# A change to a kernel

A Trainium2 kernel in raw Bass. Each change is traced through the code before it is run; then its result is given, and at the end why.

## The inputs

From the reference program:

~~~python
kernel_name = 'mk_perceiver_d4_seqx_r8_11f6d2'
~~~

The reference program's inputs, by name, type and shape:

~~~text
x: float32 [64, 32, 128]
ctx_1024: float32 [64, 257, 128]
mask_1xSxS2_ff0: float32 [1, 32, 257]
mask_BxS2_ik0: int32 [64, 257]
L0_xattn_kernel_q: float32 [1, 1, 128, 128]
L0_xattn_kernel_k: float32 [1, 1, 128, 128]
L0_xattn_kernel_v: float32 [1, 1, 128, 128]
L0_xattn_bias_q: float32 [128]
L0_xattn_bias_k: float32 [128]
L0_xattn_bias_v: float32 [128]
L0_attn_Wqkv: float32 [128, 384]
L0_attn_Wproj: float32 [128, 128]
L0_attn_cascade_w: float32 [15]
L0_ffn_centroids: float32 [8, 128]
L0_ffn_ln_g: float32 [8, 128]
L0_ffn_ln_b: float32 [8, 128]
L0_ffn_w1: float32 [8, 512, 128]
L0_ffn_b1: float32 [8, 512]
L0_ffn_w2: float32 [8, 128, 512]
L0_ffn_b2: float32 [8, 128]
L1_xattn_Wq: float32 [128, 1024]
L1_xattn_bq: float32 [1024]
L1_xattn_Wk: float32 [128, 1024]
L1_xattn_bk: float32 [1024]
L1_xattn_Wv: float32 [128, 1024]
L1_xattn_bv: float32 [1024]
L1_xattn_Wo: float32 [1024, 128]
L1_xattn_bo: float32 [128]
L1_attn_Wq: float32 [1024, 128]
L1_attn_Wk: float32 [1024, 128]
L1_attn_Wv: float32 [1024, 128]
L1_attn_Wa: float32 [1024, 128]
L1_attn_ba: float32 [1024]
L1_attn_Wb: float32 [16, 128]
L1_attn_bb: float32 [16]
L1_attn_Wg: float32 [16, 128]
L1_attn_bg: float32 [16]
L1_attn_WaR: float32 [1024, 128]
L1_attn_baR: float32 [1024]
L1_attn_Wo: float32 [128, 1024]
L1_attn_ln_w: float32 [128]
L1_attn_ln_b: float32 [128]
L1_ffn_weight: float32 [128, 128]
L1_ffn_bias: float32 [128]
L2_xattn_q_w: float32 [128, 128]
L2_xattn_q_b: float32 [128]
L2_xattn_k_w: float32 [128, 128]
L2_xattn_k_b: float32 [128]
L2_xattn_v_w: float32 [128, 128]
L2_xattn_v_b: float32 [128]
L2_attn_wq: float32 [128, 16, 64]
L2_attn_bq: float32 [16, 64]
L2_attn_wk: float32 [128, 16, 64]
L2_attn_bk: float32 [16, 64]
L2_attn_wv: float32 [128, 16, 64]
L2_attn_bv: float32 [16, 64]
L2_attn_wo: float32 [16, 64, 128]
L2_attn_bo: float32 [128]
L2_ffn_gate_w: float32 [16, 128]
L2_ffn_Wg: float32 [16, 512, 128]
L2_ffn_Wu: float32 [16, 512, 128]
L2_ffn_Wd: float32 [16, 128, 512]
L2_ffn_Sg: float32 [256, 128]
L2_ffn_Su: float32 [256, 128]
L2_ffn_Sd: float32 [128, 256]
L3_xattn_Wq: float32 [128, 128]
L3_xattn_bq: float32 [128]
L3_xattn_Aq: float32 [16, 128]
L3_xattn_Bq: float32 [128, 16]
L3_xattn_Wf: float32 [256, 128]
L3_xattn_bf: float32 [256]
L3_xattn_Af: float32 [16, 128]
L3_xattn_Bf: float32 [256, 16]
L3_xattn_Wp: float32 [128, 128]
L3_xattn_bp: float32 [128]
L3_xattn_Ap: float32 [16, 128]
L3_xattn_Bp: float32 [128, 16]
L3_attn_Wq: float32 [128, 128]
L3_attn_Wk: float32 [128, 128]
L3_attn_Wv: float32 [128, 128]
L3_attn_Wo: float32 [128, 128]
L3_ffn_Ws: float32 [8, 128]
L3_ffn_bs: float32 [8]
L3_ffn_W1: float32 [8, 128, 128]
L3_ffn_b1: float32 [8, 128]
L3_ffn_W2: float32 [8, 128, 128]
L3_ffn_b2: float32 [8, 128]
~~~

## The kernel

This version passes the check below. Parts that the changes do not touch are left out, as marked.

~~~python
from contextlib import ExitStack
import concourse.bass as bass
import numpy as np
from concourse import mybir
PHASES = (0, 1, 2, 3, 4, 5, 6, 7, 8, 9, 10, 11)
F32 = mybir.dt.float32
BF16 = mybir.dt.bfloat16
I32 = mybir.dt.int32
ALU = mybir.AluOpType
ACT = mybir.ActivationFunctionType
AX = mybir.AxisListType
ds = bass.ds
B, T, D = 64, 32, 128
N = B * T
S2 = 257
KC, NKC = 86, 3
SP2 = KC * NKC
H = 16
CH = 512
NCH = N // CH
TB = 128 // T
GROUPS, STRIP = B // 4, 9
# ... lines 23 to 74 left out
class Core:
    def __init__(self, nc, ctx, arr, out):
        self.nc, self.ctx, self.arr, self.out = nc, ctx, arr, out
# ... lines 78 to 100 left out
class Norm:
# ... lines 102 to 121 left out
    def sync(self, sp):
        k = self.k
        if self.arrivals:
            consts_in, chunk_in = self.arrivals
            sp.dma_start(k.c[:], k.arr["consts"]).then_inc(consts_in, 16)
            for c in range(NCH):
                sp.dma_start(k.X[:, c * CH:(c + 1) * CH], k.arr["xT"][:, c * CH:(c + 1) * CH]).then_inc(chunk_in[c], 16)
        if self.weights:
            for tile, name in self.weights[1]:
                sp.dma_start(tile, k.arr[name]).then_inc(self.weights[0], 16)
# ... lines 132 to 225 left out
def l0_xattn(k):
    nc, ph, nm = k.nc, ExitStack(), "l0x_"
    s = {n: k.sem(nm + n) for n in ("pad", "bias", "q_mm", "q", "kp_mm", "kp", "v_mm", "v0", "v", "sc_mm", "sc",
                                    "turned", "o_mm", "x")}
    ctx_in = [k.sem(nm + f"ctx{j}") for j in range(2)]
    groups, width, third = B // 4, STRIP * 32, STRIP // 3
    with ph:
# ... lines 233 to 236 left out
        mask = k.sb(nm + "mask", [128, S2], ctx=ph)
        q = k.sb(nm + "q", [128, N], ctx=ph)
        ctxT = k.sb(nm + "ctxT", [128, 2, 4, width], ctx=ph)
        kp = k.sb(nm + "kp", [128, 4, SP2], ctx=ph)
# ... lines 241 to 245 left out
        weights = loads(k, "l0x_", ((wq[:], "L0_xattn_kernel_q"), (wk[:], "L0_xattn_kernel_k"),
                                         (wv[:], "L0_xattn_kernel_v"), (bcol[:], "l0x_bcol"), (bv[:], "l0x_bv"),
                                         (mask[:], "l0x_mask")))
# ... lines 249 to 251 left out
        def _(sp):
            norm.sync(sp)
            for g in range(groups):
                if g >= 2:
                    sp.wait_ge(s["v_mm"], 3 * (g - 1))
                sp.dma_start(ctxT[:, g % 2, :, :SP2],
                             k.arr["ctxT"][:, g * 4 * SP2:(g + 1) * 4 * SP2].rearrange("p (c m) -> p c m", c=4)
                             ).then_inc(ctx_in[g % 2], 16)
        @block.tensor
        def _(pe):
            norm.tensor(pe)
            def keys(g, c):
# ... lines 264 to 268 left out
                nc.tensor.matmul(kp_ps[:, :SP2], wk[:], ctxT[:, g % 2, c, :SP2], start=True, stop=True
                                 ).then_inc(s["kp_mm"], 1)
            def values(g, m):
# ... lines 272 to 276 left out
                for j in range(third):
                    at = (m * third + j) * 32
                    for c in range(4):
                        mm = nc.tensor.matmul(v_ps[t % 2][32 * c:32 * c + 32, j * D:(j + 1) * D],
                                              ctxT[:, g % 2, c, at:at + 32], wv[:], start=True, stop=True)
                mm.then_inc(s["v_mm"], 1)
            def score(g):
                pe.wait_ge(s["kp"], 4 * g + 4)
                if g > 0:
                    pe.wait_ge(s["sc"], g)
                for c in range(4):
                    at = (4 * g + c) * T
                    mm = nc.tensor.matmul(sc_ps[32 * c:32 * c + 32, :S2], q[:, at:at + T], kp[:, c, :S2], start=True,
                                          stop=True)
                mm.then_inc(s["sc_mm"], 1)
            def merge(g):
# ... lines 293 to 296 left out
                for j in range(STRIP):
                    for c in range(4):
                        r = slice(32 * c, 32 * c + 32)
# ... lines 300 to 306 left out
            for g in range(groups):
                keys(g, 0)
                values(g, 0)
                keys(g, 1)
                values(g, 1)
                keys(g, 2)
# ... lines 313 to 316 left out
                keys(g, 3)
                values(g, 2)
                score(g)
            merge(groups - 1)
        @block.scalar
        def _(act):
            norm.scalar(act)
            def take_keys(g, c):
# ... lines 325 to 327 left out
                nc.scalar.activation(kp[:, c, :], kp_ps[:, :SP2], ACT.Relu, bias=bcol[:, 1:2]).then_inc(s["kp"], 1)
# ... lines 329 to 346 left out
        def _(dve):
            norm.vector(dve)
            def take_values(g, m):
                t = 3 * g + m
                dve.wait_ge(s["v_mm"], t + 1)
# ... lines 352 to 356 left out
            def weights(g):
# ... lines 358 to 360 left out
                nc.vector.scalar_tensor_tensor(out=sc[:, g % 2, :S2], in0=sc_ps[:, :S2], scalar=0.0, in1=mask[:],
# ... lines 362 to 373 left out
            nc.vector.memset(ctxT[:, :, :, SP2:], 0.0).then_inc(s["pad"], 1)
# ... lines 375 to 386 left out
def l0_attn(k):
    nc, ph = k.nc, ExitStack()
    s = {n: k.sem("l0a_" + n) for n in ("set", "group", "p_mm", "turn", "qk", "v_mm", "vd", "ks", "sc_mm", "kept", "step", "shift", "exp",
                                        "att", "mean_mm", "t_mm", "t", "o_mm", "o", "out_mm", "x")}
    with ph:
# ... lines 392 to 413 left out
        def _(pe):
            norm.tensor(pe)
            def front(c):
# ... lines 417 to 431 left out
                mm.then_inc(s["v_mm"], 1)
            def scores(c):
                for g in range(4):
                    r = slice(32 * g, 32 * g + 32)
# ... lines 436 to 460 left out
            def values(h, x):
# ... lines 462 to 464 left out
                m = slice(32 * (h % 4), 32 * (h % 4) + 32)
# ... lines 466 to 506 left out
        def _(act):
            norm.scalar(act)
            def keys(c):
# ... lines 510 to 516 left out
            def rows(c):
                act.wait_ge(s["v_mm"], c + 1)
# ... lines 519 to 540 left out
            for c in range(NCH):
                keys(c)
# ... lines 543 to 557 left out
        def _(dve):
            norm.vector(dve)
            step = Steps(dve, s["step"])
            spread = lambda m: m.unsqueeze(2).to_broadcast([128, half, T])
            cos, sin = (k.const(n).unsqueeze(1).to_broadcast([128, CH // T, T]) for n in ("cos", "sin"))
            v3 = lambda x: x.rearrange("p (b t) -> p b t", t=T)
            def rotate(c):
                for n in range(2):
# ... lines 566 to 569 left out
                    dst, at = qk[:, c % 2, n, :], pair(c, n)
                    nc.vector.tensor_tensor(v3(dst), v3(k.ps[at][:]), cos, ALU.mult)
                    nc.vector.tensor_tensor(v3(tmp[:, n]), v3(k.ps[at + 1][:]), sin, ALU.mult).then_inc(s["turn"], 1)
# ... lines 573 to 593 left out
            nc.vector.tensor_copy(v3(below[:]), k.const("causal").unsqueeze(1).to_broadcast([128, CH // T, T])
# ... lines 595 to 611 left out
def l3_xattn(k):
    nc, ph = k.nc, ExitStack()
    s = {n: k.sem("l3x_" + n) for n in ("fold_mm", "fold", "set", "p_mm", "q", "ks", "vd", "sc_mm", "shift", "exp", "step",
                                        "at", "o_mm", "o", "wide_mm", "wide", "bias_mm", "bias", "out_mm", "x")}
    scale, units = float((D // H) ** -0.5), 4 * NCH
    with ph:
# ... lines 618 to 641 left out
        def _(pe):
# ... lines 643 to 653 left out
            def rows(c):
# ... lines 655 to 658 left out
                for t in range(4):
                    at = c * CH + t * 128
                    mm = nc.tensor.matmul(v_ps[:, t * D:(t + 1) * D], head[:, at:at + 128], wf[:, 2, :], start=True,
                                          stop=True)
                mm.then_inc(s["p_mm"], 1)
            def scores(u):
                c, g = u // 4, u % 4
                r = slice(32 * g, 32 * g + 32)
# ... lines 667 to 679 left out
            def values(u):
                c, g = u // 4, u % 4
                pe.wait_ge(s["at"], u + 1)
# ... lines 683 to 740 left out
        def _(act):
# ... lines 742 to 747 left out
            def keys(c):
# ... lines 749 to 774 left out
            keys(0)
            rows(0)
            for u in range(units):
# ... lines 778 to 783 left out
                if g == 1 and c + 1 < NCH:
                    keys(c + 1)
# ... lines 786 to 789 left out
        def _(dve):
# ... lines 791 to 793 left out
            spread = lambda m: m.unsqueeze(2).to_broadcast([128, CH // T, T])
# ... lines 795 to 799 left out
            def soften(u):
# ... lines 801 to 807 left out
                nc.vector.transpose(attT[:, u % 2, :], a[:, u % 2, :]).then_inc(s["at"], 1)
# ... lines 809 to 818 left out
            nc.vector.tensor_copy(segments(below[:]), k.const("causal").unsqueeze(1).to_broadcast([128, CH // T, T])
# ... lines 820 to 838 left out
def routed_experts(k, nm, e, f4, gated, last=False):
# ... lines 840 to 858 left out
    with ph:
# ... lines 860 to 869 left out
        before, each, base = sb("before", [128, e, NT + 1]), sb("each", [128, e, NT]), sb("base", [128, e, NT])
        num, need, ends = sb("num", [128, e, 1]), sb("need", [128, e, e]), sb("ends", [128, e + 1])
        nt, shift, one = sb("nt", [128, e]), sb("shift", [128, e]), sb("one", [128, e * NT])
        which, wide = sb("which", [128, tiles]), sb("wide", [128, tiles, e])
# ... lines 874 to 986 left out
        def _(dve):
# ... lines 988 to 990 left out
            iota = k.const("iota")[:, :e].unsqueeze(1).to_broadcast([128, NT, e])
            bc = lambda m: m.unsqueeze(2).to_broadcast([128, NT, e])
# ... lines 993 to 1016 left out
            else:
                step(tt(p[:], logits, bs[:].unsqueeze(1).to_broadcast([128, NT, e]), ALU.add))
# ... lines 1019 to 1044 left out
            step(tt(need[:], num[:].to_broadcast([128, e, e]), steps256.unsqueeze(1).to_broadcast([128, e, e]), ALU.is_gt))
# ... lines 1046 to 1049 left out
            step(tt(wide[:], firsts.unsqueeze(2).to_broadcast([128, tiles, e]),
                    ends[:, 1:].unsqueeze(1).to_broadcast([128, tiles, e]), ALU.is_ge))
# ... lines 1052 to 1059 left out
            step(tt(rank[:], rank[:], shift[:].unsqueeze(1).to_broadcast([128, NT, e]), ALU.add))
# ... lines 1061 to 1086 left out
            def results(j):
# ... lines 1088 to 1090 left out
                b2 = w[:, j % nw, ob2:ob2 + D].unsqueeze(1).to_broadcast([128, halves, D])
# ... lines 1092 to 1110 left out
        def _(pool):
            norm.loaded(pool)
            def weights(j):
# ... lines 1114 to 1116 left out
                nc.gpsimd.indirect_dma_start(w[:, j % nw, :], None, k.arr[nm + "w"],
# ... lines 1118 to 1139 left out
def l2_ffn(k):
# ... lines 1141 to 1144 left out
    names = ("in", "gate_mm", "row", "sm_in", "sm_exp", "p", "prep", "rep_mm", "rep", "tab", "spread", "zero", "acc0",
             "flag", "sum_mm", "tally", "v_mm", "total", "off_mm", "cum", "steps", "sh_in", "sh_mm", "sh_g", "sh_h",
# ... lines 1147 to 1155 left out
    with ph:
# ... lines 1157 to 1189 left out
        def _(sp):
            norm.sync(sp)
            for dst, name in ((gw[:], "l2f_gw"), (cc[:], "l2f_cc"), (js[:], "l2f_js")):
                sp.dma_start(dst, k.arr[name]).then_inc(s["in"], 16)
            sp.dma_start(ws[:], k.arr["l2f_s"].rearrange("o p c -> (o p) c")).then_inc(s["sh_in"], 16)
# ... lines 1195 to 1205 left out
            for ex in range(e):
                if ex >= nw:
                    sp.wait_ge(s["y_mm"], ex - nw + 1)
                sp.dma_start(w[:, ex % nw, :], k.arr["l2f_w"][ex]).then_inc(w_in[ex % nw], 16)
# ... lines 1210 to 1216 left out
        def _(pe):
# ... lines 1218 to 1236 left out
            def places(ex):
                if ex >= 1:
                    pe.wait_ge(s["cbs"], ex)
                for j in range(per):
                    r = ex * per + j
                    mm = nc.tensor.matmul(cb[:, j * span:(j + 1) * span], hot[:, r:r + 1].to_broadcast([128, 128]), cum[:],
# ... lines 1243 to 1305 left out
            nc.tensor.matmul(k.ps[1][:, 16:17], lower, qtot[:], start=False, stop=True).then_inc(s["v_mm"], 1)
# ... lines 1307 to 1340 left out
        def _(act):
# ... lines 1342 to 1363 left out
            for c in range(NCH):
                nc.scalar.copy(prep[:, c * 4:(c + 1) * 4, :].rearrange("p t (e j) -> p t e j", j=per),
                               p[:, c * 4:(c + 1) * 4, :].unsqueeze(3).to_broadcast([128, 4, e, per])
# ... lines 1367 to 1388 left out
        def _(dve):
# ... lines 1390 to 1430 left out
            bc = lambda m: m[:].unsqueeze(2).to_broadcast([128, NT, e])
# ... lines 1432 to 1458 left out
            dve.wait_ge(s["v_mm"], 1)
# ... lines 1460 to 1638 left out
def l2_attn(k):
    nc, ph, hp, w2 = k.nc, ExitStack(), H // 2, 1024
    steps = NCH * hp
    s = {n: k.sem("l2a_" + n) for n in ("v_mm", "v", "p_mm", "neg", "exp", "relu", "phi", "a_mm", "a", "y_mm", "den", "rec",
                                        "quot", "turn_mm", "ones", "y", "o_mm", "x")}
    with ph:
# ... lines 1645 to 1657 left out
        strip = lambda b: slice(b * T, b * T + T)
        chunk = lambda c: slice(c * CH, (c + 1) * CH)
# ... lines 1660 to 1666 left out
        def _(pe):
# ... lines 1668 to 1676 left out
            def values(piece):
# ... lines 1678 to 1685 left out
                nc.tensor.matmul(bank_of(piece)[:], k.XN[:, c * CH + t * 128:c * CH + (t + 1) * 128],
                                 wv[:, n * 512:(n + 1) * 512], start=True, stop=True).then_inc(s["v_mm"], 1)
            def weights_of(g):
# ... lines 1689 to 1693 left out
                for t in range(4):
                    for b in range(4):
                        for h in range(2):
                            r, cols = slice(h * 64, h * 64 + 64), strip(4 * t + b)
# ... lines 1698 to 1777 left out
        def _(dve):
# ... lines 1779 to 1789 left out
            def take_values(piece):
                c, t, n = piece // 8, piece % 8 // 2, piece % 2
                dve.wait_ge(s["v_mm"], piece + 1)
# ... lines 1793 to 1801 left out
            def quotient(g):
# ... lines 1803 to 1809 left out
                for i in range(2):
                    tt(quot[:, g % 2, 2 * i:2 * i + 2].rearrange("p t h d -> p (t h) d"), nd[i][:, :, :64],
                       rden[:, 4 * i:4 * i + 4].unsqueeze(2).to_broadcast([128, 4, 64]), ALU.mult).then_inc(s["quot"], 1)
# ... lines 1813 to 1833 left out
def l3_attn(k):
# ... lines 1835 to 1838 left out
    with ph:
# ... lines 1840 to 1853 left out
        def _(pe):
# ... lines 1855 to 1861 left out
            def rows(c, n, bank):
                if n == 2 and c > 0:
                    pe.wait_ge(s["v"], c)
                for t in range(4):
                    at = c * CH + t * 128
                    mm = nc.tensor.matmul(bank[:, t * D:(t + 1) * D], k.XN[:, at:at + 128], w[:, n, :], start=True, stop=True)
                mm.then_inc(s["p_mm"], 1)
            def states(c):
# ... lines 1870 to 1874 left out
                for t in range(4):
                    for b in range(TB):
                        r = slice(b * T, (b + 1) * T)
# ... lines 1878 to 1887 left out
            def reads(c):
                pe.wait_ge(s["kv"], c * 5 + 5)
                for t in range(4):
                    for b in range(TB):
                        at = t * 128 + b * T
                        mm = nc.tensor.matmul(y_ps[t // 2][b * T:(b + 1) * T, t % 2 * wide:(t % 2 + 1) * wide],
                                              phi[:, c % 2, 0, at:at + T], kv[:, t * TB + b, :], start=True, stop=True)
# ... lines 1895 to 1936 left out
        def _(dve):
            norm.vector(dve)
            blk = k.const("blk8").unsqueeze(1).to_broadcast([128, 4, D])
            heads = k.const("hmask").unsqueeze(1).to_broadcast([128, CH // T, H])
# ... lines 1941 to 1949 left out
            def own(c):
# ... lines 1951 to 1956 left out
                sums = turn_ps[:, :CH // T].unsqueeze(2).to_broadcast([128, CH // T, H])
                nc.vector.tensor_tensor(kv[:, :, D:], sums, heads, ALU.mult).then_inc(s["kv"], 1)
            def divide(c):
                for j in range(2):
# ... lines 1961 to 1966 left out
                    nc.vector.tensor_tensor(y[:, 2 * j:2 * j + 2, :].rearrange("p t (h e) -> p t h e", h=H),
                                            x[:, :, :D].rearrange("p t (h e) -> p t h e", h=H),
                                            r.unsqueeze(3).to_broadcast([128, 2, H, D // H]), ALU.mult).then_inc(s["y"], 1)
# ... lines 1970 to 1982 left out
def l1_xattn(k):
    nc, ph, hp = k.nc, ExitStack(), H // 2
    with ph:
        wqk, wvo = (k.sb("l1x_" + n, [128, H, D], ctx=ph) for n in ("wqk", "wvo"))
        bqk, bo = k.sb("l1x_bqk", [128, H], ctx=ph), k.sb("l1x_bo", [128, 2], ctx=ph)
        with ExitStack() as st:
# ... lines 1989 to 1994 left out
            with nc.Block() as block:
# ... lines 1996 to 1999 left out
                def _(pe):
                    norm.tensor(pe)
                    norm.ready(pe, NCH - 1)
                    for h in range(H):
                        r = slice(64 * (h % 2), 64 * (h % 2) + 64)
# ... lines 2005 to 2035 left out
def strip_attention(k, nm, wqk, bqk, wvo, bo, ph):
    nc = k.nc
    s = {n: k.sem(nm + n) for n in ("q_mm", "qx", "s_mm", "mx", "exp", "rec", "norm", "pt", "u_mm", "u", "o_mm", "x",
                                    "pad")}
    keys_in, vals_in = ([k.sem(nm + f"{n}{j}") for j in range(2)] for n in ("keys_in", "vals_in"))
    keys = k.sb(nm + "keys", [128, 2, 4, SP2], ctx=ph)
# ... lines 2042 to 2048 left out
    cols = lambda g: slice(g * 128, g * 128 + 128)
    weigh_at, project_at = (2, 3, 4, 6, 7, 8, 10, 11, 12), (5, 9, 13, 15)
    with nc.Block() as block:
        @block.sync
        def _(sp):
            for g in range(GROUPS):
                if g >= 2:
                    sp.wait_ge(s["s_mm"], 16 * (g - 1))
                sp.dma_start(keys[:, g % 2].rearrange("p c m -> p (c m)"),
                             k.arr["ctxT"][:, g * 4 * SP2:(g + 1) * 4 * SP2]).then_inc(keys_in[g % 2], 16)
                if g >= 2:
                    sp.wait_ge(s["u_mm"], g - 1)
                sp.dma_start(vals[:, g % 2].rearrange("p j d -> p (j d)"), k.arr["ctx_strips"][g]
                             ).then_inc(vals_in[g % 2], 16)
        @block.tensor
        def _(pe):
# ... lines 2065 to 2075 left out
            def score(g, n):
                t = 16 * g + n
                if n == 0:
                    pe.wait_ge(keys_in[g % 2], (g // 2 + 1) * 16)
                if n % 4 == 0:
                    pe.wait_ge(s["qx"], 4 * g + n // 4 + 1)
                if t >= 3:
                    pe.wait_ge(s["exp"], t - 2)
                for c in range(4):
                    mm = nc.tensor.matmul(s_ps[t % 3][32 * c:32 * c + 32, :S2], qx[:, g % 2, n, 32 * c:32 * c + 32],
                                          keys[:, g % 2, c, :S2], start=True, stop=True)
                mm.then_inc(s["s_mm"], 1)
            def weigh(g, j):
# ... lines 2089 to 2093 left out
                for c in range(4):
                    r = slice(32 * c, 32 * c + 32)
# ... lines 2096 to 2111 left out
            for i in range(-1, GROUPS + 1):
                for n in range(16):
                    if i + 1 < GROUPS:
                        score(i + 1, n)
# ... lines 2116 to 2146 left out
        def _(dve):
            def take_queries(g, r):
                dve.wait_ge(s["q_mm"], 4 * g + r + 1)
                if g >= 2:
                    dve.wait_ge(s["s_mm"], 16 * (g - 2) + 4 * r + 4)
                nc.vector.tensor_tensor(qx[:, g % 2, 4 * r:4 * r + 4, :], m_ps.rearrange("p (h t) -> p h t", h=4),
                                        bqk[:, 4 * r:4 * r + 4].unsqueeze(2).to_broadcast([128, 4, 128]), ALU.add
                                        ).then_inc(s["qx"], 1)
            def maximum(t):
                dve.wait_ge(s["s_mm"], t + 1)
# ... lines 2157 to 2173 left out
            for r in range(4):
                take_queries(0, r)
            last = 16 * GROUPS
            for t in range(last + 2):
                if t < last:
                    maximum(t)
                if 1 <= t <= last:
                    inverse(t - 1)
                if t >= 2:
                    turn(t - 2)
                if t % 16 == 2 and t // 16 >= 2:
                    result(t // 16 - 2)
                if t % 16 in project_at and t // 16 + 1 < GROUPS:
                    take_queries(t // 16 + 1, project_at.index(t % 16))
            result(GROUPS - 2)
            result(GROUPS - 1)
        @block.gpsimd
        def _(pool):
            for t in range(16 * GROUPS):
                pool.wait_ge(s["rec"], t + 1)
                nc.gpsimd.tensor_scalar(p[:, t % 4, :S2], p[:, t % 4, :S2], col[:, 2, t % 4:t % 4 + 1], None, ALU.mult
                                        ).then_inc(s["norm"], 1)
def l2_xattn(k):
    nc, ph, nm = k.nc, ExitStack(), "l2x_"
    names = ("w", "q_mm", "q", "qx", "k_mm", "v_mm", "keys", "vals", "mask", "table", "s_mm", "mx", "exp", "rec", "lane",
             "t_mm", "pt0", "pt1", "u_mm", "own", "sum", "o", "x", "pad")
    s = {n: k.sem(nm + n) for n in names}
    key_in, val_in, mask_in = ([k.sem(nm + f"{n}{j}") for j in range(2)] for n in ("key_in", "val_in", "mask_in"))
    table = nc.dram_tensor("l2x_table", (1, B * SP2), BF16, kind="Internal").ap()
    turns = B // 2
    with ph:
        w, b = k.sb("l2x_w", [128, 3, D], ctx=ph), k.sb("l2x_b", [128, 3], ctx=ph)
        q = k.sb("l2x_q", [128, N], ctx=ph)
        one, pick = k.sb("l2x_one", [128, 128], BF16, ctx=ph), k.sb("l2x_pick", [128, 2 * T], ctx=ph)
        mask_i, mask_b = k.sb("l2x_mask_i", [B, SP2], I32, ctx=ph), k.sb("l2x_mask_b", [B, SP2], BF16, ctx=ph)
        mask = k.sb("l2x_mask", [128, 2, SP2], BF16, ctx=ph)
        ctxK, ctxV, keys = (k.sb(nm + n, [128, 2, SP2], ctx=ph) for n in ("ctxK", "ctxV", "keys"))
        vals = k.sb(nm + "vals", [KC, 2, NKC, D], ctx=ph)
        qx = k.sb(nm + "qx", [128, 2, 4, T], ctx=ph)
        p = k.sb(nm + "p", [128, 2, 4, SP2], ctx=ph)
        pt = k.sb(nm + "pt", [KC, 2, NKC, H * T], ctx=ph)
        top, sums, rec = (k.sb(nm + n, [128, 2, 4], ctx=ph) for n in ("top", "sums", "rec"))
        lane = k.sb(nm + "lane", [128, 2, 4, T], ctx=ph)
        own, o, t = k.sb(nm + "own", [128, 2, 4, T], ctx=ph), k.sb(nm + "o", [128, 2, T], ctx=ph), k.sb(nm + "t", [128, 2, T], ctx=ph)
        s_ps, t_ps, k_ps, u_ps = k.ps[0:4], k.ps[4:6], k.ps[6], k.ps[7]
        mine, delta = pick[:, :T], pick[:, T:]
        norm = Norm(k, ph, base=4)
        block = ph.enter_context(nc.Block())
        def since(eng, sem, i, n):
            if type(i) is int:
                if i * 2 + n > 0:
                    eng.wait_ge(sem, i * 2 + n)
            else:
                eng.wait_ge(sem, i * 2 + n)
        def twice(eng, sem, i, n):
            if type(i) is int:
                if i * 4 + n > 0:
                    eng.wait_ge(sem, i * 4 + n)
            else:
                eng.wait_ge(sem, i * 4 + n)
        def each(eng, sem, i, n):
            if type(i) is int:
                if i * 8 + n > 0:
                    eng.wait_ge(sem, i * 8 + n)
            else:
                eng.wait_ge(sem, i * 8 + n)
        def turns_of(eng, body):
            for l in range(2):
                body(0, l, True, True)
            with eng.Fori(1, turns - 1) as i:
                for l in range(2):
                    body(i, l, True, True)
            for l in range(2):
                body(turns - 1, l, l == 0, False)
        @block.sync
        def _(sp):
            norm.sync(sp)
            sp.dma_start(w[:], k.arr["l2x_w"]).then_inc(s["w"], 16)
            sp.dma_start(b[:], k.arr["l2x_b"]).then_inc(s["w"], 16)
            sp.dma_start(pick[:], k.arr["l2x_pick"]).then_inc(s["w"], 16)
# ... lines 2254 to 2275 stand in the diff
                since(pool, s["s_mm"], i * 2, l * 2 - 2) if type(i) is int else pool.wait_ge(s["s_mm"], i * 4 + (l * 2 - 2))
                nc.gpsimd.tensor_tensor(qx[:, l], q[:, ds((i * 2 + l) * T, T)].unsqueeze(1).to_broadcast([128, 4, T]),
                                        k.const("hmask4").unsqueeze(2).to_broadcast([128, 4, T]), ALU.mult
                                        ).then_inc(s["qx"], 1)
            def lanes(i, l):
                since(pool, s["rec"], i, l + 1)
                since(pool, s["u_mm"], i, l - 1)
                nc.gpsimd.tensor_tensor(lane[:, l % 2], rec[:, l % 2].unsqueeze(2).to_broadcast([128, 4, T]),
                                        delta.unsqueeze(1).to_broadcast([128, 4, T]), ALU.mult).then_inc(s["lane"], 1)
            pool.wait_ge(s["q"], NCH)
            spread(0, 0)
            spread(0, 1)
            lanes(0, 0)
            with pool.Fori(1, turns) as i:
                for l in range(2):
                    spread(i, l)
                    lanes(i, l - 1)
            lanes(turns - 1, 1)
        @block.tensor
        def _(pe):
            norm.tensor(pe)
            def make_keys(i, l):
                sl = l % 2
                pe.wait_ge(key_in[sl], (i + l // 2) * 16 + 16)
                since(pe, s["vals"], i, l - 1)
                nc.tensor.matmul(k_ps[:, :SP2], w[:, 1, :], ctxK[:, sl, :], start=True, stop=True).then_inc(s["k_mm"], 1)
            def make_values(i, l):
                pe.wait_ge(val_in[l % 2], (i + l // 2) * 16 + 16)
                for c in range(NKC):
                    mm = nc.tensor.matmul(k_ps[:KC, c * D:(c + 1) * D], ctxV[:, l % 2, c * KC:(c + 1) * KC], w[:, 2, :],
                                          start=True, stop=True)
                mm.then_inc(s["v_mm"], 1)
            def score(i, l):
                sl = l % 2
                since(pe, s["qx"], i, l + 1)
                since(pe, s["keys"], i, l + 1)
                pe.wait_ge(mask_in[sl], (i + l // 2) * 16 + 16)
                each(pe, s["exp"], i, 4 * l)
                for j in range(4):
                    r = slice(32 * j, 32 * j + 32)
                    nc.tensor.matmul(s_ps[j][:, :S2], qx[r, sl].rearrange("p h q -> p (h q)"), keys[r, sl, :S2], start=True,
                                     stop=False)
                for j in range(4):
                    r = slice(32 * j, 32 * j + 1)
                    mm = nc.tensor.matmul(s_ps[j][:, :S2], one[r, :], mask[r, sl, :S2], start=False, stop=True)
                    if j % 2 == 1:
                        mm.then_inc(s["s_mm"], 1)
            def turn(i, l, j):
                each(pe, s["exp"], i, 4 * l + j + 1)
                twice(pe, s["pt0" if j % 2 == 0 else "pt1"], i, 2 * l + j // 2)
                for c in range(NKC):
                    mm = nc.tensor.transpose(t_ps[j % 2][:KC, c * 128:(c + 1) * 128], p[:, l, j, c * KC:(c + 1) * KC],
                                             k.const("ident"))
                mm.then_inc(s["t_mm"], 1)
            def weigh(i, l):
                sl = l % 2
                twice(pe, s["pt0"], i, 2 * l + 2)
                twice(pe, s["pt1"], i, 2 * l + 2)
                since(pe, s["vals"], i, l + 1)
                since(pe, s["lane"], i, l + 1)
                since(pe, s["o"], i, l)
                for c in range(NKC):
                    for f in range(4):
                        nc.tensor.matmul(u_ps[32 * f:32 * f + 32, :128], vals[:, sl, c, 32 * f:32 * f + 32],
                                         pt[:, sl, c, 128 * f:128 * f + 128], start=(c == 0), stop=(c == NKC - 1))
                for f in range(4):
                    mm = nc.tensor.matmul(u_ps[32 * f:32 * f + 32, 128:128 + T], mine, lane[:, sl, f, :], start=True,
                                          stop=True)
                mm.then_inc(s["u_mm"], 1)
            pe.wait_ge(s["w"], 4 * 16)
            for c in range(NCH):
                norm.ready(pe, c)
                nc.tensor.matmul(k.ps[c][:], w[:, 0, :], k.XN[:, c * CH:(c + 1) * CH], start=True, stop=True
                                 ).then_inc(s["q_mm"], 1)
            pe.wait_ge(s["q"], NCH)
            make_keys(0, 0)
            pe.wait_ge(s["keys"], 1)
            make_keys(0, 1)
            score(0, 0)
            pe.wait_ge(s["keys"], 2)
            make_values(0, 0)
            def body(i, l, one_more, two_more):
                turn(i, l, 0)
                if one_more:
                    score(i, l + 1)
                if two_more:
                    make_keys(i, l + 2)
                turn(i, l, 1)
                if type(i) is not int or i * 2 + l > 0:
                    weigh(i, l - 1)
                turn(i, l, 2)
                if two_more:
                    since(pe, s["keys"], i, l + 3)
                elif one_more:
                    since(pe, s["vals"], i, l + 1)
                if one_more:
                    make_values(i, l + 1)
                turn(i, l, 3)
            turns_of(pe, body)
            weigh(turns - 1, 1)
        def take_turned(eng, copy, i, l, j):
            each(eng, s["t_mm"], i, 4 * l + j + 1)
            if j < 2:
                since(eng, s["u_mm"], i, l - 1)
            copy(pt[:, l, :, j * 128:(j + 1) * 128],
                 t_ps[j % 2][:KC, :NKC * 128].rearrange("p (c r) -> p c r", c=NKC)
                 ).then_inc(s["pt0" if j % 2 == 0 else "pt1"], 1)
        @block.scalar
        def _(act):
            norm.scalar(act)
            def take_keys(i, l):
                since(act, s["k_mm"], i, l + 1)
                twice(act, s["s_mm"], i, 2 * l - 2)
                nc.scalar.activation(keys[:, l % 2, :], k_ps[:, :SP2], ACT.Identity, bias=b[:, 1:2]).then_inc(s["keys"], 1)
            def take_values(i, l):
                since(act, s["v_mm"], i, l + 1)
                since(act, s["u_mm"], i, l - 1)
                nc.scalar.copy(vals[:, l % 2].rearrange("p c d -> p (c d)"), k_ps[:KC, :NKC * D]).then_inc(s["vals"], 1)
            def exp(i, l, j):
                twice(act, s["mx"], i, 2 * l + j // 2 + 1)
                each(act, s["t_mm"], i, 4 * l + j - 7)
                if j == 0:
                    since(act, s["rec"], i, l - 1)
                nc.scalar.activation(p[:, l % 2, j, :S2], s_ps[j][:, :S2], ACT.Exp, bias=top[:, l % 2, j:j + 1],
                                     accum_out=sums[:, l % 2, j:j + 1]).then_inc(s["exp"], 1)
            act.wait_ge(s["pad"], 1)
            take_keys(0, 0)
            take_keys(0, 1)
            for j in range(4):
                exp(0, 0, j)
            take_values(0, 0)
            def body(i, l, one_more, two_more):
                if two_more:
                    take_keys(i, l + 2)
                take_turned(act, nc.scalar.copy, i, l, 1)
                if one_more:
                    for j in range(4):
                        exp(i, l + 1, j)
                take_turned(act, nc.scalar.copy, i, l, 3)
                if one_more:
                    take_values(i, l + 1)
            turns_of(act, body)
        @block.vector
        def _(dve):
            norm.vector(dve)
            nc.vector.memset(one[:], 1.0)
            nc.vector.memset(p[:, :, :, S2:], 0.0).then_inc(s["pad"], 1)
            dve.wait_ge(s["w"], 4 * 16)
            for c in range(NCH):
                dve.wait_ge(s["q_mm"], c + 1)
                nc.vector.tensor_scalar(q[:, c * CH:(c + 1) * CH], k.ps[c][:], b[:, 0:1],
                                        float(1.0 / np.sqrt(np.float32(D // H))), ALU.add, ALU.mult).then_inc(s["q"], 1)
            nc.vector.tensor_scalar(mask_b[:], mask_i[:], 0.0, NEG, ALU.is_gt, ALU.mult).then_inc(s["mask"], 1)
            def maxima(i, l, pair):
                twice(dve, s["s_mm"], i, 2 * l + pair + 1)
                nc.vector.tensor_reduce(top[:, l % 2, 2 * pair:2 * pair + 2], k.psum[:, 2 * pair:2 * pair + 2, :S2], AX.X,
                                        ALU.max, negate=True).then_inc(s["mx"], 1)
            def inverse(i, l):
                each(dve, s["exp"], i, 4 * l + 4)
                since(dve, s["lane"], i, l - 1)
                nc.vector.reciprocal(rec[:, l % 2], sums[:, l % 2]).then_inc(s["rec"], 1)
            def results(i, l):
                g, sl = i * 2 + l, l % 2
                since(dve, s["u_mm"], i, l + 1)
                nc.vector.tensor_tensor(own[:, sl], u_ps[:, :128].rearrange("p (h q) -> p h q", h=4),
                                        k.const("hmask4").unsqueeze(2).to_broadcast([128, 4, T]), ALU.mult
# ... lines 2442 to 2448 left out
                x = k.X[:, ds(g * T, T)]
# ... lines 2450 to 2467 left out
def l1_attn(k):
    nc, ph, hp, pairs = k.nc, ExitStack(), H // 2, 2
    slot = lambda h: hp * (h % 2) + h // 2
    names = ("src", "srcv", "k_mm", "k", "q_mm", "q", "gate_mm", "gate", "nb_mm", "nb", "small", "bc_mm", "kn", "v_mm", "v",
# ... lines 2472 to 2475 left out
    with ph:
# ... lines 2477 to 2511 left out
        bank_q = lambda i: 0 if i == 0 else bank("B")
# ... lines 2513 to 2533 left out
        def _(act):
# ... lines 2535 to 2546 left out
            def take_k(i):
# ... lines 2548 to 2550 left out
                for j in range(2):
                    act.wait_ge(s["k_mm"], i * 2 + j + 1)
# ... lines 2553 to 2584 left out
            def gather(i):
# ... lines 2586 to 2589 left out
                at = kc[:].rearrange("p (t c) -> p c t", t=T)
                copy(at[:, :H, :], ms[:, i % 2, :, 0, :])
                copy(at[:, H:, :], mr[:, i % 2, :, 1, :]).then_inc(s["kc"], 1)
# ... lines 2593 to 2611 left out
            def source_v(i):
                if i > 0:
                    act.wait_ge(s["v_mm"], i * 2)
# ... lines 2615 to 2629 left out
            for i in range(NT + 2):
# ... lines 2631 to 2636 left out
                if old:
                    take(i - 2, "y_mm", ya, "A", "y")
                    take(i - 2, "z_mm", ya, "B", "t")
# ... lines 2640 to 2653 left out
                if old:
                    take(i - 2, "z2_mm", ya, "B", "t2")
# ... lines 2656 to 2664 left out
                if i == NT:
                    widen_x(i - 1)
                    take(i - 1, "v_mm", v, "A", "v")
                if old:
                    take(i - 2, "o_mm", rd, "B", "o")
# ... lines 2670 to 2674 left out
                if mid and i != NT:
                    take(i - 1, "v_mm", v, "A", "v")
# ... lines 2677 to 2679 left out
        def _(pe):
# ... lines 2681 to 2690 left out
            def project_k(i):
# ... lines 2692 to 2696 left out
                projected(i, 1, bank("A"), "k_mm")
# ... lines 2698 to 2725 left out
            def broadcast(i, first):
                pe.wait_ge(s["small"], i + 1)
                for p in range(first, first + 4):
# ... lines 2729 to 2732 left out
                    r = slice(32 * (p % 4), 32 * (p % 4) + 32)
                    nc.tensor.matmul(k.ps[turned[p % 4]][:, :384], hsel[r, p // 4, :], small[r].rearrange("p n t -> p (n t)"),
                                     start=True, stop=True).then_inc(s["bc_mm"], 1)
            def fill(n, first, last, lv, bank0, w, per):
                moving = rows(first, last, lv)
                for e in range(hp):
                    for b in range(TB):
                        for pr in range(2):
                            rr = slice(64 * pr, 64 * pr + 64)
# ... lines 2742 to 2767 left out
            def apply(i, name, lhs, rhs, done, base=None):
# ... lines 2769 to 2772 left out
                for h in range(H):
                    for r in range(2):
                        rr = slice(64 * r, 64 * r + 64)
# ... lines 2776 to 2782 left out
            def values(i):
# ... lines 2784 to 2788 left out
                for j in range(2):
                    nc.tensor.matmul(k.ps[bank("A") + j][:], srcv[:], wv[:, j * 512:(j + 1) * 512], start=True, stop=True
                                     ).then_inc(s["v_mm"], 1)
# ... lines 2792 to 2797 left out
            def step_z(i):
# ... lines 2799 to 2802 left out
                apply(i, "B", wide(3), ya, "z_mm", v)
# ... lines 2804 to 2808 left out
            def step_p(i):
                pe.wait_ge(s["wideM"], i * 5 + 2)
                pe.wait_ge(s["u"], i * 2 + 2)
                apply(i, "B", wide(0), u, "p_mm", v)
# ... lines 2813 to 2817 left out
            def step_z2(i):
# ... lines 2819 to 2822 left out
                apply(i, "B", wide(4), ya, "z2_mm", rd)
# ... lines 2824 to 2826 left out
            def step_o(i):
# ... lines 2828 to 2831 left out
                for h in range(H):
                    for r in range(2):
                        rr = slice(64 * r, 64 * r + 64)
                        out = k.ps[bank("B") + r][64 * (h % 2):64 * (h % 2) + 64, h // 2 * 64:h // 2 * 64 + 64]
# ... lines 2836 to 2923 left out
        def _(dve):
# ... lines 2925 to 2928 left out
            def norms(i):
# ... lines 2930 to 2933 left out
                tt(small[:, 1:3, :], small[:, 1:3, :], small[:, 0:1, :].to_broadcast([128, 2, 128]), ALU.mult
                   ).then_inc(s["small"], 1)
            def keys(i):
# ... lines 2937 to 2939 left out
                for p in range(hp + 1):
# ... lines 2941 to 2944 left out
                    if p > 0:
                        j = p - 1
                        dve.wait_ge(s["kr"], i * 8 + p)
                        tt(cols[:, :2, j * 128:(j + 1) * 128],
                           k.ps[turned[j % 4]][:, 128:384].rearrange("p (n t) -> p n t", n=2),
                           kk[:, j:j + 1, :].to_broadcast([128, 2, 128]), ALU.mult).then_inc(s["kn"], 1)
# ... lines 2951 to 2959 left out
            def total(n, gate, lv, up):
# ... lines 2961 to 2963 left out
                at = (m if up else m // 2) - 1
                return tots[:, n].rearrange("p g (n z) -> p g n z", z=m)[:, :, :, at:at + 1]
            def advance(i, n, gate, feats, lv, mm, done):
# ... lines 2967 to 2971 left out
                tt(x, x, over.to_broadcast([128, feats.stop - feats.start, 32 * (16 >> lv), m]), ALU.mult)
                c = half(cols[:, 2 * n].rearrange("p (g t) -> p g t", t=T), lv, 0)
                ins = tt(c, c, total(n, gate, lv, 1).to_broadcast(wide), ALU.mult)
# ... lines 2975 to 2983 left out
            def mask(lv, f):
                m = 1 << lv
                return lmask[:, lv].rearrange("p (n m) -> p n m", m=m).unsqueeze(1).to_broadcast([128, hp * f, 16 // m, m])
            top = lmask[:, LEVELS - 1].unsqueeze(1).to_broadcast([128, hp, T // 2])
            odd = lambda x: x.rearrange("p h f (n two) -> p h f n two", two=2)[:, :, :, :, 1]
            below = lambda h, f: lmask[:, 0].unsqueeze(1).unsqueeze(2).to_broadcast([128, h, f, T // 2])
            parity = lambda x: x.rearrange("p h (n two) -> p h n two", two=2)
            diag = lambda h, e: (imask[:].rearrange("p (n two) -> p n two", two=2)[:, :, e].unsqueeze(1)
                                 .to_broadcast([128, h, T // 2]))
            def keep_s(i, lv):
                dve.wait_ge(s["mS_mm"], i * LEVELS + lv + 1)
                m_ = ms[:, i % 2]
                if lv == 0:
# ... lines 2997 to 3001 left out
                    hs = [slice(hp * (n % 2) + hh * (n // 2), hp * (n % 2) + hh * (n // 2) + hh) for n in range(4)]
# ... lines 3003 to 3013 left out
                for pr in range(2):
                    hs, bank_, m = slice(hp * pr, hp * pr + hp), k.ps[pr], 1 << lv
                    if lv < LEVELS - 1:
                        ins = vc.copy_predicated(cut(m_[:, hs], m), mask(lv, 3),
# ... lines 3018 to 3024 left out
            def keep_r(i, lv):
                dve.wait_ge(s["mR_mm"], i * LEVELS + lv + 1)
                m_, m, hs = mr[:, i % 2], 1 << lv, [slice(hp * pr, hp * pr + hp) for pr in range(2)]
# ... lines 3028 to 3040 left out
                for pr in range(2):
                    bank_ = k.ps[2 + pr]
                    if lv < LEVELS - 1:
                        ins = vc.copy_predicated(cut(m_[:, hs[pr]], m), mask(lv, 2),
# ... lines 3045 to 3059 left out
            def merge(m):
                nb, lb, xb = T // (2 * m), blocks(lt, m), blocks(xi, m)
                lo, hi = slice(0, m), slice(m, 2 * m)
# ... lines 3063 to 3066 left out
                left = lambda x, r: x[:, :, r:r + 1, :].to_broadcast([128, nb, m, m])
# ... lines 3068 to 3076 left out
            def merge_last(n):
                m = 8
                lb, xb = blocks(lt, m), blocks(xi, m)
                lo, hi = slice(0, m), slice(m, 2 * m)
                w4 = wmat[:, :m * m].rearrange("p (r c) -> p r c", r=m)
                t4 = tmp[:, :512].rearrange("p (r c k) -> p r c k", r=m, c=m)
                left = lambda x: x.unsqueeze(2).to_broadcast([128, m, m, m])
                right = lambda x: x.rearrange("p k c -> p c k").unsqueeze(1).to_broadcast([128, m, m, m])
# ... lines 3085 to 3101 left out
            advance_s = lambda i, lv: advance(i, 0, a, slice(0, 3), lv, "mS_mm", "rowS")
            advance_r = lambda i, lv: advance(i, 1, ar, slice(5, 7), lv, "mR_mm", "rowR")
            norms(0)
            keys(0)
# ... lines 3106 to 3108 left out
            for i in range(NT + 2):
# ... lines 3110 to 3157 left out
                if new:
                    keys(i + 1)
# ... lines 3160 to 3167 left out
def program(nc, arr, out):
    ctx = ExitStack()
    with ctx:
        k = Core(nc, ctx, arr, out)
# ... lines 3172 to 3179 left out
def laid_out(a):
    f = lambda v: np.ascontiguousarray(v)
    ctx = a["ctx_1024"]
    pad = np.concatenate([ctx, np.zeros((B, SP2 - S2, D), ctx.dtype)], 1)
    m = a["mask_1xSxS2_ff0"][0]
    r = {
        "xT": f(a["x"].reshape(N, D).T),
        "consts": constants(),
        "ctxT": f(pad.transpose(2, 0, 1).reshape(D, B * SP2)),
# ... lines 3189 to 3258 left out
    strips = np.concatenate([ctx, np.zeros((B, STRIP * 32 - S2, D), ctx.dtype)], 1).reshape(B // 4, 4, STRIP, 32, D)
    r["ctx_strips"] = f(strips.transpose(0, 1, 3, 2, 4).reshape(B // 4, 128, STRIP * D))
    M = a["mask_BxS2_ik0"]
    r["ctx_mask"] = f(np.concatenate([M, np.zeros((B, SP2 - S2), M.dtype)], 1))
# ... lines 3263 to 3300 left out
def kernel(**inputs):
# ... lines 3302 to 3305 left out
    arr = {n: nc.dram_tensor("in_" + n, v.shape, mybir.dt.from_np(v.dtype), kind="ExternalInput").ap()
           for n, v in arrays.items()}
    out = nc.dram_tensor("out_xT", (D, N), F32, kind="ExternalOutput").ap()
    program(nc, arr, out)
    r = run_bass_kernel_spmd(nc, [{"in_" + n: v for n, v in arrays.items()}], core_ids=[0])
    return np.ascontiguousarray(r.results[0]["out_xT"].T).reshape(B, T, D)
~~~

## The check

Each version is built for the chip and then run in the instruction-level simulator with its race detector on. The run must end, and the outputs must be finite and agree with the reference within bounds. A version can fail by a data race, a semaphore race, a deadlock, NaN or inf, wrong values, a read of memory that it has not written, or a refusal by the build. The simulator fills memory that was never written with NaN and refuses most reads of bytes that still belong to an earlier tile.

## Change 1, to the kernel above

~~~diff
--- before.py
+++ after.py
@@ -2254,22 +2254,25 @@
             sp.dma_start(mask_i[:], k.arr["ctx_mask"]).then_inc(s["w"], 16)
             for l in range(2):
                 sp.dma_start(ctxK[:, l, :], k.arr["ctxT"][:, l * SP2:(l + 1) * SP2]).then_inc(key_in[l], 16)
-                sp.dma_start(ctxV[:, l, :], k.arr["ctxT"][:, l * SP2:(l + 1) * SP2]).then_inc(val_in[l], 16)
             sp.wait_ge(s["mask"], 1)
             sp.dma_start(table.rearrange("o (b m) -> (o b) m", b=B), mask_b[:]).then_inc(s["table"], 16)
             sp.wait_ge(s["table"], 16)
-            for l in range(2):
-                sp.dma_start(mask[0:128:32, l, :], table[:, l * SP2:(l + 1) * SP2].to_broadcast([4, SP2])
-                             ).then_inc(mask_in[l], 16)
+            sp.dma_start(mask[0:128:32, 0, :], table[:, :SP2].to_broadcast([4, SP2])).then_inc(mask_in[0], 16)
+            def load_values(at, l):
+                sp.dma_start(ctxV[:, l, :], k.arr["ctxT"][:, at]).then_inc(val_in[l], 16)
+            def load_mask(at, l):
+                sp.dma_start(mask[0:128:32, l, :], table[:, at].to_broadcast([4, SP2])).then_inc(mask_in[l], 16)
             with sp.Fori(1, turns) as i:
                 for l in range(2):
                     sp.wait_ge(s["k_mm"], i * 2 + (l - 1))
                     sp.dma_start(ctxK[:, l, :], k.arr["ctxT"][:, ds(i * (2 * SP2) + l * SP2, SP2)]).then_inc(key_in[l], 16)
-                    sp.wait_ge(s["s_mm"], i * 4 + (2 * l - 2))
-                    sp.dma_start(mask[0:128:32, l, :], table[:, ds(i * (2 * SP2) + l * SP2, SP2)].to_broadcast([4, SP2])
-                                 ).then_inc(mask_in[l], 16)
-                    sp.wait_ge(s["v_mm"], i * 2 + (l - 1))
-                    sp.dma_start(ctxV[:, l, :], k.arr["ctxT"][:, ds(i * (2 * SP2) + l * SP2, SP2)]).then_inc(val_in[l], 16)
+                    load_values(ds(i * (2 * SP2) + (l - 2) * SP2, SP2), l)
+                    load_mask(ds(i * (2 * SP2) + (l - 1) * SP2, SP2), 1 - l)
+            sp.wait_ge(s["k_mm"], B - 1)
+            load_values(slice((B - 2) * SP2, (B - 1) * SP2), 0)
+            load_mask(slice((B - 1) * SP2, B * SP2), 1)
+            sp.wait_ge(s["k_mm"], B)
+            load_values(slice((B - 1) * SP2, B * SP2), 1)
         @block.gpsimd
         def _(pool):
             def spread(i, l):
~~~

### Trace

1. The diff, in order.
   - Sync preamble: the loads of `ctxV` for strips 0 and 1 go.
   - Sync preamble: the mask loads shrink from two slots to slot 0 only (strip 0, `mask_in[0]`).
   - New helpers `load_values(at, l)` (ctxV slot l, `val_in[l]`) and `load_mask(at, l)` (mask slot l, `mask_in[l]`).
   - Loop: the waits on `s["s_mm"]` and `s["v_mm"]` go. After the `k_mm` wait and the `ctxK` load come values at offset `(l - 2)` strips into slot l and a mask at offset `(l - 1)` strips into slot `1 - l`.
   - Tail: wait `k_mm` >= 63, values 62 into slot 0, mask 63 into slot 1, wait `k_mm` >= 64, values 63 into slot 1.

2. Strip numbering. B = 64, turns = 32, strip g = 2i + l. At loop step g the sync engine waits `k_mm` >= g - 1, then loads keys g, values g - 2 (slot g%2) and mask g - 1 (slot (g-1)%2). First trip i=1, l=0: the values offset is 514 - 514 = 0 and the mask offset is 514 - 257 = 257, strip 1. Last trip g = 63: keys 63, values 61, mask 62. The tail adds values 62 and 63 and mask 63. Every strip is loaded once, in rising order per slot, so the counts `(i + l // 2) * 16 + 16` still name the right load. Offsets stay in [0, 64*257).

3. Can the delayed loads starve the tensor queue? Its order is keys 0, keys 1, score 0, values 0, then body(g): turn, score g+1, keys g+2, turn, weigh g-1, turn, values g+1, turn. Score g+1 needs mask g+1, loaded at step g+2 after `k_mm` >= g+1, which is keys g, already issued before body(g). Values g+1 needs step g+3, `k_mm` >= g+2, which is keys g+1, issued in body(g-1) or the prologue. Values 0 needs step 2 with `k_mm` >= 1. At the end mask 63 needs keys 62 (body 60) and is used in body 62; values 63 needs keys 63 (body 61) and is used in body 62. No cycle.

4. Is ctxV overwritten while being read? Values g-2 replaces values g-4. The wait `k_mm` >= g - 1 means keys g-2 completed. For g = 4 that is keys 2, in body(0), after `make_values(0, 0)` of the prologue. For g = 5 it is keys 3, in body(1), after values 1 in body(0). For a middle g = 30, keys 28 is in body(26) and values 26 in body(25). The Trainium skill's page on TensorE states that matmuls start and complete in program order, so the keys increment covers the earlier values matmuls. Tail: values 62 replaces 60 (body 59) behind keys 62 (body 60); values 63 replaces 61 (body 60) behind keys 63 (body 61). Closed. The `val_in` counts are ordered too, because values g-4 waited for its own load before those matmuls.

5. Is mask overwritten while being read? Mask g-1 replaces mask g-3, which score g-3 reads by `one[r, :], mask[r, sl, :S2]`. In steady state keys g-2 is in body(g-4), whose code runs `score(i, l + 1)`, that is score g-3, before `make_keys(i, l + 2)`. For g = 4: keys 2 follows score 1 in body(0). For g = 30: keys 28 follows score 27. For the tail: keys 62 follows score 61 in body(60). These close by the same completion order.

6. The first trips are not steady state, so g = 3 (i=1, l=1) is run separately. The wait is `sp.wait_ge(s["k_mm"], i * 2 + (l - 1))` = 2. The mask load is strip 2 into slot `1 - l` = 0, which held strip 0. `k_mm` = 2 is reached by `make_keys(0, 1)` in the prologue, and the prologue reads:
   `make_keys(0, 1)` then `score(0, 0)`.
   Score 0 is the reader of mask slot 0 and stands after the matmul that raises `k_mm` to 2. The increment therefore says nothing about score 0.

7. Does anything else hold the sync engine back at that point? Its previous waits are `s["mask"]`, `s["table"]` and `k_mm` >= 1, all earlier. The removed line would have given `s_mm` >= 4 + 2 - 2 = 4 - 0, corrected by hand: i*4 + 2l - 2 = 4 for the old load of mask 3, and 2 for mask 2 at l = 0. The old load of mask 2 waited for both score 0 increments; no such wait remains. Score 0 itself waits on `qx`, `keys`, `mask_in[0]` >= 16, and `exp` at 0; none of these is ordered before or after the new DMA. The DMA into `mask[0:128:32, 0, :]` and the tensor reads of rows 0, 32, 64, 96 of slot 0 are unordered.

8. The same load also meets the load of mask 0. Nothing on the sync engine or behind `k_mm` >= 2 waits for `mask_in[0]` = 16, since keys matmuls wait only on `key_in`. Two writes to slot 0 are unordered, and the DMA page of the Trainium skill says that DMAs on one queue are not ordered by it and that two in flight on one semaphore can fill each other's count. So `mask_in[0]` >= 16 in score 0 could be met by a mix of increments: a semaphore race beside the data race.

9. Remaining places. ctxK at g still waits for keys g-2, unchanged. Mask slot 1 is first written at step 2 and next at step 4, behind keys 2, which follows score 1: ordered. The table is read only after `s["table"]` >= 16. Destinations and dtypes are those of the old lines.

10. Weighing. The fault is confined to step g = 3: mask 2 overwrites slot 0 with no order against score 0 or the load of mask 0. The missing order holds on every schedule. The DMA's write comes before its semaphore increments, so the memory conflict is met ahead of the mixed count on `mask_in[0]`, which ranks second. Wrong values would depend on timing and rank last. The forecast is a data race on the mask slot 0.

Verdict before the run: it fails with a data race (chance of passing: 5 in 100).

### Result

The version failed with a data race.

~~~text
RaceCondition: Single-core race (core 0)
WRITE(l2x_mask) without proper synchronization with prior op READ(l2x_mask) which is PE instruction #20570, but this WRITE is only synchronized with PE instructions through #20565. The current op is SDMA packets on HWDGE queue of SP (qSPDynamicHW) engines 0,1,2,3 (#109 on engine 0).
Prior Instruction I-34172 :  PE Matmult out=[dt.float32@psum_set:[[4096, 128], [1, 257]]] in=[dt.bfloat16@l2x_mask_set:[[516, 1], [1, 257]], dt.bfloat16@l2x_one_set:[[128, 1], [1, 128]]] start_tensor_calc=False stop_tensor_calc=True tile_size=(32, 128) tile_position=(0, 0) 
Current Instruction I-34049 :  SP DMACopy out=[dt.bfloat16@l2x_mask_set:[[16512, 4], [1, 258]], R64[SP_bcreg0_lo:SP_bcreg0_hi]] in=[dt.bfloat16@l2x_table_set:R[SP_tmp_34047][[0, 4], [1, 258]], R64[SP_bcreg0_lo:SP_bcreg0_hi]] queue=qSPDynamicHW mode=Copy oob_is_err=True cce_op=AluOpType.bypass single_packet=False ant_dge_precooked=False  update:S[l2x_mask_in0]+=16
~~~

## Trying a fix

Step 6 found this: the WRITE is mask 2 (`update:S[l2x_mask_in0]`), PE #20565 is `make_keys(0, 1)`, and #20570 is score 0's first mask matmul, four `qx` matmuls later. `k_mm` = 2 must follow score 0; swapping the prologue supplies that without restoring `s_mm`.

~~~diff
--- before.py
+++ after.py
@@ -2354,6 +2354,6 @@
             make_keys(0, 0)
             pe.wait_ge(s["keys"], 1)
+            score(0, 0)
             make_keys(0, 1)
-            score(0, 0)
             pe.wait_ge(s["keys"], 2)
             make_values(0, 0)
~~~

With score 0 ahead of keys 1, `k_mm` >= 2 covers both the reads of mask slot 0 and the wait on `mask_in[0]`, so the load race and the mixed count close as well. The new risk is a cycle: score 0 needs only keys 0, `qx` and mask 0 from the preamble, none of which waits for keys 1. All counts stay. A hidden fault in the delayed values loads is the remaining doubt. Chance of passing: 91 in 100.

The patched version passed the check.

The run confirms that with `score(0, 0)` ahead of `make_keys(0, 1)` the check passes; the patched version was not run on a chip. The patch cures the fault and keeps the whole change. It gives up the start of keys 1, and of the loads behind `k_mm` >= 2, before score 0. Another place to mend is the sync loop: a wait for `s["s_mm"]` >= `i * 4 + (2 * l - 4)` before `load_mask` (not run).

## Why change 1 failed

The rule, from the message and the code, is that a wait for `k_mm` covers PE work only up to the instruction that raised the semaphore to the awaited count. Before the change, the load of strip 2 came at i=1, l=0 behind the removed `s_mm` wait, 4 + 0 - 2 = 2, and that protected the read. On a chip nothing orders the failing pair either, so score 0 could read strip 2's mask, depending on timing (not run).

The trace in hindsight. Step 6 decided it by running the i=1, l=1 trip apart from the steady state; the result bears out step 6 and the conclusion of step 7. Step 7's "none of these is ordered before or after the new DMA" is false of `keys` >= 1: the prologue waits for it before keys 1, whose increment the DMA waits for. That does not order score 0's reads. Step 2 is false in its arithmetic: "514 - 514 = 0", "257, strip 1" and "[0, 64*257)". SP2 is 86*3 = 258, so the offsets are 516 - 516 = 0 and 516 - 258 = 258, and the bound is 64*258 = 16512. The strip map is unaffected.

Step 8's "keys matmuls wait only on `key_in`" is too narrow: `make_keys` also has a wait on `vals`, skipped in the prologue, and `keys` >= 1 stands before keys 1. Neither covers `mask_in[0]`, so its second fault follows from the code, though it was not reported. The patched version lacks it: there `k_mm` = 2 also follows the `mask_in[0]` >= 16 wait inside score 0.

Step 10's "The DMA's write comes before its semaphore increments" is false on a chip. By the Trainium skill's DMA page, the issuing sequencer posts the increments of the engines that a hardware-generated DMA does not use at once, without waiting for data. The message names four engines, so that is 12 of the 16. The missing order that was reported does not depend on this.

To carry over. When a buffer's own release wait is replaced by another operation's semaphore, check in the prologue and the tail as well as the steady state that the last reader's completion is ordered before the increment that meets the wait.
